# A change to a kernel

A Trainium2 kernel in raw Bass. Each change is traced through the code before it is run; then its result is given, and at the end why.

## The inputs

From the reference program:

~~~python
kernel_name = 'mk_audio_tower_d2_tok_aud1d512_r4_7bc3e2'
~~~

The reference program's inputs, by name, type and shape:

~~~text
x: float32 [64, 5000]
L0_tok_weight: float32 [16, 5000, 128]
L0_tok_bias: float32 [16, 128]
L0_tok_mask: float32 [5000, 128]
L0_attn_Wq: float32 [128, 512]
L0_attn_Wkv: float32 [128, 1024]
L0_attn_Wo: float32 [512, 128]
L0_attn_mu: float32 [2, 8, 64]
L0_attn_gamma: float32 [128]
L0_attn_beta: float32 [128]
L0_ffn_gate_w: float32 [64, 128]
L0_ffn_w1: float32 [64, 128, 128]
L0_ffn_w3: float32 [64, 128, 128]
L0_ffn_w2: float32 [64, 128, 128]
L0_ffn_sw1: float32 [128, 352]
L0_ffn_sw3: float32 [128, 352]
L0_ffn_sw2: float32 [352, 128]
L1_attn_ln1_g: float32 [128]
L1_attn_ln1_b: float32 [128]
L1_attn_Wq: float32 [128, 128]
L1_attn_bq: float32 [128]
L1_attn_Wk: float32 [128, 128]
L1_attn_bk: float32 [128]
L1_attn_Wv: float32 [128, 128]
L1_attn_bv: float32 [128]
L1_attn_Wo: float32 [128, 128]
L1_attn_bo: float32 [128]
L1_attn_ln2_g: float32 [128]
L1_attn_ln2_b: float32 [128]
L1_attn_W1: float32 [128, 512]
L1_attn_b1: float32 [512]
L1_attn_W2: float32 [512, 128]
L1_attn_b2: float32 [128]
L1_ffn_gate_w: float32 [8, 128]
L1_ffn_w1: float32 [8, 512, 128]
L1_ffn_w2: float32 [8, 128, 512]
L1_ffn_w3: float32 [8, 512, 128]
L1_ffn_sw1: float32 [512, 128]
L1_ffn_sw2: float32 [128, 512]
~~~

## The kernel

This version passes the check below. Parts that the changes do not touch are left out, as marked.

~~~python
from contextlib import ExitStack
import concourse.bass as bass
from concourse import mybir
F32 = mybir.dt.float32
F32R = mybir.dt.float32r
U32 = mybir.dt.uint32
ALU = mybir.AluOpType
ACT = mybir.ActivationFunctionType
AX = mybir.AxisListType
P = 128
S, B, D = 64, 16, 128
NT = S * B // P
ROWS = S * B
G = 5000
GT = G // P
GR = G - GT * P
NHEAD, DH = 8, 64
NC = NHEAD * DH // P
SCALE = DH ** -0.5
E0, K0 = 64, 8
SLOTS = 4
IS_CHUNKS = 3
H1, DH1 = 8, 16
# ... lines 24 to 29 stand in the diff
RING = 6
FEW = P * 3
def audio_tower(nc, a, out):
    ctx = ExitStack()
    with ctx:
        def sb(name, shape, dt=F32):
            return ctx.enter_context(nc.sbuf_tensor(name, shape, dt))
        def sem(name):
# ... lines 38 to 50 stand in the diff
        mu = sb("mu", [P, 2, NC])
        gate0 = sb("gate0", [P, E0])
# ... lines 53 to 66 left out
        H = sb("H", [P, NT, D])
        Y = sb("Y", [P, NT, D])
        XN = sb("XN", [P, NT, D])
# ... lines 70 to 74 left out
        over = ring[:].rearrange("p j n -> p (j n)")
# ... lines 76 to 85 left out
        LQ = [[sb(f"LQ{u}{n2}", [P, 2, NC, P]) for n2 in range(2)] for u in range(2)]
        RK = [[sb(f"RK{u}{n2}", [P, NC, P]) for n2 in range(2)] for u in range(2)]
        ksq = [sb(f"ksq{u}", [P, NC, P]) for u in range(2)]
        vt = [sb(f"vt{u}", [P, NHEAD * DH]) for u in range(2)]
# ... lines 90 to 96 left out
        XTh = sb("XTh", [P, ROWS], F32R)
        XTl = sb("XTl", [P, ROWS], F32R)
        few = [sb(f"few{u}", [P, FEW]) for u in range(SLOTS)]
        fewh13 = [sb(f"fewh13{u}", [P, 2 * P], F32R) for u in range(2)]
        fewl13 = [sb(f"fewl13{u}", [P, 2 * P], F32R) for u in range(2)]
        fewh2 = [sb(f"fewh2{u}", [P, P], F32R) for u in range(2)]
        fewl2 = [sb(f"fewl2{u}", [P, P], F32R) for u in range(2)]
        comb_b = [over[:, u * ROWS:(u + 1) * ROWS] for u in range(SLOTS)]
        act_s = [sb(f"act_s{u}", [P, 512]) for u in range(2)]
        act_g = [sb(f"act_g{u}", [P, 512]) for u in range(2)]
# ... lines 107 to 116 stand in the diff
        HN2 = HN
        VA = sb("VA", [P, NT, H1, DH1 + 1])
        qbd = [LQ[u][0][:].rearrange("p a c r -> p (a c) r") for u in range(2)]
        am = [LQ[u][1][:].rearrange("p a c r -> p (a c) r") for u in range(2)]
# ... lines 121 to 130 stand in the diff
            (mu[:].rearrange("p c k -> p (c k)"), a["mu_cols"]),
# ... lines 132 to 143 left out
        names = """first_loaded const_loaded tail_loaded tok_masked tok_used tok_done h0_ready fill_done va_filled ones_filled xn_ready
# ... lines 145 to 148 left out
            lmax_sub lexp comb_ready combT_done combT_copied comb_stored ht_done ht_copied
            few_loaded0 few_loaded1 few_loaded2 few_loaded3 row_loaded0 row_loaded1 row_loaded2 row_loaded3 w13h_ready w13l_ready w2h_ready w2l_ready
# ... lines 151 to 162 stand in the diff
        def steps(eng, step):
            def peeled(t):
                step(t, t % 2, lambda d: 0 <= t + d < NT)
            for t in range(-2, 2):
                peeled(t)
            with eng.Fori(1, NT // 2 - 1) as i:
                for u in range(2):
                    step(2 * i + u, u, lambda d: True)
# ... lines 171 to 186 stand in the diff
            return isinstance(w, int) and W1 <= w < W1 + C1
# ... lines 188 to 190 left out
        def _(sp):
# ... lines 192 to 196 left out
            with sp.Fori(1, GT // RING) as r:
                for j in range(RING):
                    sp.wait_ge(s["tok_used"], RING * (r - 1) + j + 1)
                    load_tile(r * RING + j, j)
            for j in range(GT % RING):
                k = GT // RING * RING + j
                sp.wait_ge(s["tok_used"], k - RING + 1)
                load_tile(k, j)
# ... lines 205 to 232 stand in the diff
                sp.dma_start(o[:, 4 * h:4 * h + 4, :], H[:, 4 * h:4 * h + 4, :]).then_inc(s["out_stored"], 16)
            sp.wait_ge(s["out_stored"], 32)
        @block.scalar
# ... lines 236 to 241 stand in the diff
                               ).then_inc(s["h0_ready"], 1)
            def attention(t, u, has):
                v = 1 - u
                if has(1):
                    act.wait_ge(s["k_done"], t + 2)
                    wait(act, "x_done", 2 * t)
                    for n2 in range(2):
                        rows = slice(S * n2, S * n2 + S)
# ... lines 250 to 253 left out
                if has(-1):
                    act.wait_ge(s["pT_done"], t)
                    wait(act, "pv_done", t - 2)
                    nc.scalar.copy(pT[v][:], bank[6][:].rearrange("p (c r) -> p c r", c=NC)).then_inc(s["pT_ready"], 1)
# ... lines 258 to 281 left out
                if has(0):
                    act.wait_ge(s["e_ready"], t + 1)
                    nc.scalar.activation(sc[u][:], sc[u][:], ACT.Exp, scale=-1.0).then_inc(s["p_exp"], 1)
            steps(act, attention)
            def copy_transposed(n, h, b, dst):
                act.wait_ge(s["tr_done"], 2 * n + h + 1)
                src = bank[b][:] if len(dst.shape) == 2 else bank[b][:].rearrange("p (t d) -> p t d", d=D)
                nc.scalar.copy(dst, src).then_inc(s["tr_copied"], 1)
            def XT_half(h):
                return XT[:, 512 * h:512 * h + 512]
            def x_high(n, h):
                act.wait_ge(s["tr_copied"], 2 * n + h + 1)
                nc.scalar.copy(XTh[:, 512 * h:512 * h + 512], XT_half(h)).then_inc(s["xth_ready"], 1)
            def logits_copy(layer, e):
                for h in range(2):
# ... lines 297 to 306 stand in the diff
                wait(act, "h_done", 2 * (w - 1))
                wait(act, "w13l_ready", w - 1)
                nc.scalar.copy(fewh13[u % 2][:], few[u][:, 0:2 * P]).then_inc(s["w13h_ready"], 1)
            def w2_high(w, u):
# ... lines 311 to 321 stand in the diff
            def hidden_high(n, m):
# ... lines 323 to 342 stand in the diff
            x_high(0, 0)
            for h in range(2):
                act.wait_ge(s["ht_done"], h + 1)
                nc.scalar.copy(HT[:, 512 * h:512 * h + 512], bank[2 + h][:]).then_inc(s["ht_copied"], 1)
            w13_high(0, 0, 0)
            copy_transposed(0, 1, 1, XT_half(1))
# ... lines 349 to 356 stand in the diff
                copy_transposed(2, h, h, XT_half(h))
                cols = slice(512 * h, 512 * h + 512)
# ... lines 359 to 377 left out
            w13_high(W1, W1 // SLOTS, W1 % SLOTS)
            for h in range(2):
# ... lines 380 to 386 stand in the diff
            def roots(n, count):
# ... lines 388 to 393 left out
            def attention(t, u, has):
                if has(2):
# ... lines 396 to 399 left out
                    wait(pool, "xT_done", t + 1)
# ... lines 401 to 413 stand in the diff
            chunks(pool, chunk, 0)
            roots(6, 4)
            for T in range(NT):
                pool.wait_ge(s["qk_ready"], 2 * (T // 4) + 1)
                wait(pool, "at_done", 2 * (T - 1))
                pool.tensor_tensor(qbd[T % 2], QT[:, P * T:P * T + P].unsqueeze(1).broadcast_to([P, H1, P]),
                                   headmask[:].unsqueeze(2).broadcast_to([P, H1, P]), ALU.mult
# ... lines 421 to 426 stand in the diff
                base, n = 0, 0
                def __call__(self, ins):
                    self.n += 1
                    ins.then_inc(s["dve_step"], 1)
                def sync(self):
                    dve.wait_ge(s["dve_step"], self.base + self.n)
                def link(self, ins):
                    self(ins)
                    self.sync()
            chain = Chain()
# ... lines 437 to 452 left out
            def normalised(dst, src, h, n, signal=None, count=0):
                dve.wait_ge(s["rstd_ready"], n)
                for T in range(4 * h, 4 * h + 4):
                    ins = dve.tensor_scalar(dst[:, T, :], src[:, T, :], mv[:, T, 0:1], rstd[:, T:T + 1],
                                            ALU.subtract, ALU.mult)
                    if signal and T == 4 * h + 3:
                        ins.then_inc(s[signal], 1)
# ... lines 460 to 462 left out
                if signal:
                    dve.wait_ge(s[signal], count)
            def half(buf, h):
                return buf[:, 4 * h:4 * h + 4, :]
            def vec(n):
                return rowvec[:, n, :].unsqueeze(1).broadcast_to([P, 4, D])
            def mask(rows, slot_ap):
# ... lines 470 to 475 stand in the diff
                    other = slice(S * (1 - n2), S * (1 - n2) + S)
# ... lines 477 to 486 left out
            for h in range(2):
                dve.wait_ge(s["h0_ready"], h + 1)
                n = stats_of(H, h)
# ... lines 490 to 495 stand in the diff
                dve.wait_ge(s["xs_ready"], NT)
                normalised(XN, Y, h, n)
                chain.link(dve.tensor_tensor(half(XN, h), half(XN, h), vec(0), ALU.mult))
                chain.link(dve.tensor_tensor(half(XN, h), half(XN, h), vec(1), ALU.add))
                dve.tensor_tensor(half(H, h), half(H, h), half(XN, h), ALU.add).then_inc(s["hsum_ready"], 1)
# ... lines 501 to 559 left out
            def x_low(layer, h):
                cols = slice(512 * h, 512 * h + 512)
                dve.wait_ge(s["xth_ready"], 2 * layer + h + 1)
# ... lines 563 to 566 left out
            TAKEN = -3.0e38
            def router0_select():
                dve.wait_ge(s["logits_copied"], 2)
# ... lines 570 to 589 stand in the diff
                chain.sync()
                for T in range(NT):
# ... lines 592 to 603 stand in the diff
                                  ).then_inc(s["w13l_ready"], 1)
# ... lines 605 to 608 left out
            def hidden(n, m, gelu):
                dve.wait_ge(s["gated_ready"], n + 1)
                dve.wait_ge(s["h_done"], n + 1)
                wait(dve, "hidh_ready", n - 1)
                wait(dve, "hidl_ready", n - 1)
                if gelu:
                    dve.tensor_copy(hid[m % 2][:], act_g[m % 2][:]).then_inc(s["hid_ready"], 1)
# ... lines 616 to 622 left out
            def chunk(w, i, u, age):
                n = 2 * w
# ... lines 625 to 631 stand in the diff
                hidden(n + 1, 2 * u + 1, is_gelu(w))
                hidden_low(n, 2 * u)
# ... lines 634 to 639 stand in the diff
            x_low(0, 1)
            router0_select()
            chunks(dve, chunk, 0)
            for h in range(2):
                dve.wait_ge(s["ht_copied"], h + 1)
                dve.wait_ge(s["y_done"], 2 * W1 - 1 + h)
# ... lines 646 to 659 left out
                dve.tensor_tensor(half(HN, h), half(HN, h), vec(3), ALU.add).then_inc(s["norm_ready"], 1)
# ... lines 661 to 691 left out
                dve.tensor_tensor(half(HN2, h), half(HN2, h), vec(5), ALU.add).then_inc(s["norm_ready"], 1)
# ... lines 693 to 716 left out
            for h in range(2):
                dve.wait_ge(s["y_done"], 2 * WEND - 1 + h)
                dve.tensor_copy(HT[:, 512 * h:512 * h + 512], bank[4 + h][:]).then_inc(s["g_ready"], 1)
# ... lines 720 to 726 stand in the diff
                return pe.matmul(bank[h][S * b2:S * b2 + S, :], src[:, B * D:B * D + S],
                                 src[:, 1024 * b2 + 512 * h:1024 * b2 + 512 * h + 512], **flags)
            def tile_products(src):
                for h in range(2):
                    for b2 in range(2):
                        mm = tok_product(src, h, b2, start=False, stop=False)
                mm.then_inc(s["tok_used"], 1)
# ... lines 734 to 760 left out
            def attention(t, u, has):
# ... lines 762 to 814 left out
                if has(-1):
                    pe.wait_ge(s["vec0_ready"], t)
                    pe.wait_ge(s["vec1_ready"], t)
                    for c in range(NC):
                        mm = pe.matmul(bank[7][:, 2 * P:3 * P], vecT[v][:, c, :, :].rearrange("p b i -> p (b i)"),
                                       wo[:, c, :], start=(c == 0), stop=(c == NC - 1))
                    mm.then_inc(s["wo_done"], 1)
# ... lines 822 to 824 left out
            def transposed(src_tile, h, b, signal="tr_done"):
                for k in range(4):
                    tr = pe.transpose(bank[b][:, P * k:P * k + P], src_tile(4 * h + k), ident[:])
                tr.then_inc(s[signal], 1)
            def XT_tile(T):
                return XT[:, P * T:P * T + P]
            def logits(gate, e, h):
                for T in range(4 * h, 4 * h + 4):
# ... lines 833 to 842 stand in the diff
            pe.wait_ge(s["norm_ready"], 1)
# ... lines 844 to 847 left out
            pe.wait_ge(s["norm_ready"], 2)
            transposed(lambda T: XN[:, T, :], 1, 1)
# ... lines 850 to 855 stand in the diff
                return pe.matmul(dst, low, x_high, start=False, stop=stop)
            def units_in(w, n, m, u, h):
                cols = slice(512 * h, 512 * h + 512)
                wait(pe, "act_ready", n - 1)
                for j in range(1 if is_gelu(w) else 2):
                    if j == 1:
                        wait(pe, "hid_ready", n - 1)
                    c = slice(P * j, P * j + P)
                    mm = three(bank[2 * j + m % 2][:], fewh13[u % 2][:, c], fewl13[u % 2][:, c], XTh[:, cols], XTl[:, cols],
                               True, True)
                    if is_gelu(w) or j == 1:
                        mm.then_inc(s["h_done"], 1)
                    else:
                        mm.then_inc(s["h1_done"], 1)
# ... lines 870 to 875 left out
            def chunk(w, i, u, age):
                n, m = 2 * w, 2 * u
                pe.wait_ge(s["w13l_ready"], w + 1)
                if age == 0:
                    pe.wait_ge(s["xtl_ready"], 2 if w == 0 else 4)
                units_in(w, n, m, u, 0)
                if age == 2:
                    unit_out(w - 2, n - 3, m - 3, isinstance(w, int) and w in (2, W1 + 2), False)
                units_in(w, n + 1, m + 1, u, 1)
                if age:
                    unit_out(w - 1, n - 2, m - 2, age == 1, False)
                if is_last(w):
                    unit_out(w - 1, n - 1, m - 1, False, False)
# ... lines 889 to 897 stand in the diff
            for h in range(2):
                transposed(XT_tile, h, h)
            def rows_product(h, b, bias, terms, signal):
                pe.matmul(bank[b][:], onesrow[:, 0:P], bvob2[:, bias, :].unsqueeze(1).broadcast_to([1, 4, D]),
                          start=True, stop=True)
                for T in range(4 * h, 4 * h + 4):
                    for left, right in terms(T):
                        mm = pe.matmul(bank[b][:, D * (T % 4):D * (T % 4) + D], left, right, start=False,
                                       stop=True, skip_group_check=True)
                mm.then_inc(s[signal], 1)
            for h in range(2):
                pe.wait_ge(s["norm_ready"], 3 + h)
# ... lines 910 to 967 left out
            for h in range(2):
                pe.wait_ge(s["norm_ready"], 7 + h)
# ... lines 970 to 973 left out
            chunks(pe, chunk, 1)
# ... lines 975 to 980 stand in the diff
    from concourse.bass_utils import run_bass_kernel_spmd as run
# ... lines 982 to 984 left out
    arrays = {"tok_main": tok[:GT * P].reshape(GT, P, TOKW), "tok_tail": tok[GT * P:]}
# ... lines 986 to 988 left out
    arrays["headones"] = (p[:, None] // S == p[None, :] // S).astype(np.float32)
# ... lines 990 to 995 stand in the diff
              "L1_attn_ln1_b", "L1_attn_ln2_g", "L1_attn_ln2_b", "L1_attn_Wq", "L1_attn_Wk", "L1_attn_Wv",
              "L1_attn_Wo", "L1_attn_W1", "L1_attn_W2"):
        arrays[n] = x[n]
    for n in ("L1_attn_bq", "L1_attn_bk"):
        arrays[n] = x[n].reshape(D, 1)
    for n in ("L1_attn_bv", "L1_attn_bo", "L1_attn_b2"):
        arrays[n] = x[n].reshape(1, D)
# ... lines 1003 to 1007 left out
    few0 = np.zeros((IS_CHUNKS + E0, P, 3, P), np.float32)
# ... lines 1009 to 1014 left out
    few0[IS_CHUNKS:, :, 0] = x["L0_ffn_w1"]
# ... lines 1016 to 1027 stand in the diff
    a = {n: nc.dram_tensor(f"in_{n}", v.shape, F32, kind="ExternalInput").ap() for n, v in arrays.items()}
# ... lines 1029 to 1032 left out
~~~

## The check

Each version is built for the chip and then run in the instruction-level simulator with its race detector on. The run must end, and the outputs must be finite and agree with the reference within bounds. A version can fail by a data race, a semaphore race, a deadlock, NaN or inf, wrong values, a read of memory that it has not written, or a refusal by the build. The simulator fills memory that was never written with NaN and refuses most reads of bytes that still belong to an earlier tile.

## Change 1, to the kernel above

~~~diff
--- before.py
+++ after.py
@@ -24,6 +24,7 @@
 FF = 512
 E1, I1 = 8, 512
 C1 = I1 // P
+MT = (ROWS - E1) // P + E1
 EPS = 1e-5
 DEN_MIN = 1e-6
 TOKW = B * D + S + D
@@ -38,13 +39,19 @@
             return ctx.enter_context(nc.semaphore(name))
         bank = [ctx.enter_context(nc.psum_tensor(f"bank{i}", [P, 512], F32)) for i in range(8)]
         comb_rows0 = nc.dram_tensor("comb_rows0", [E0, ROWS], F32).ap()
-        comb_rows1 = nc.dram_tensor("comb_rows1", [E1 * C1, ROWS], F32).ap()
+        x_grouped = nc.dram_tensor("x_grouped", [MT * P, D], F32).ap()
+        y_grouped = nc.dram_tensor("y_grouped", [MT * P, D], F32).ap()
         ident = sb("ident", [P, P])
         headones = sb("headones", [P, P])
         causal = sb("causal", [P, P])
         headmask = sb("headmask", [P, H1])
         iota8 = sb("iota8", [P, E1])
         onesrow = sb("onesrow", [1, 512])
+        before_p = sb("before_p", [P, P])
+        allones = sb("allones", [P, P])
+        before_e = sb("before_e", [P, E1, E1])
+        steps128 = sb("steps128", [P, MT])
+        row_id = sb("row_id", [P, 1])
         wq = sb("wq", [P, NHEAD * DH])
         wkv = sb("wkv", [P, 2 * NHEAD * DH])
         wo = sb("wo", [P, NC, D])
@@ -107,10 +114,9 @@
         hid = [sb(f"hid{u}", [P, 512]) for u in range(2)]
         hidh = [sb(f"hidh{u}", [P, 512], F32R) for u in range(4)]
         hidl = [sb(f"hidl{u}", [P, 512], F32R) for u in range(4)]
-        lg = sb("lg", [P, NT, E0])
-        lgr = sb("lgr", [P, NT, E0])
-        comb = sb("comb", [P, NT, E0])
-        combT = sb("combT", [E0, ROWS])
+        lg, lgr = (vt[u][:].rearrange("p (t e) -> p t e", e=E0) for u in range(2))
+        comb = ksq[0][:].rearrange("p c r -> p (c r)").rearrange("p (t e) -> p t e", e=E0)
+        combT = LQ[1][0][0:E0, :, :, :].rearrange("p a c r -> p (a c r)")
         mx = sb("mx", [P, NT, 8])
         mxi = sb("mxi", [P, NT, 8], U32)
         rs8 = sb("rs8", [P, NT])
@@ -121,10 +127,40 @@
         den = sb("den", [P, NT, H1])
         rden = sb("rden", [P, NT, H1])
         AO = XN
+        onehot = sb("onehot", [P, NT, E1])
+        rank = sb("rank", [P, NT, E1])
+        counts = sb("counts", [P, E1])
+        cmp8 = sb("cmp8", [P, E1, NT])
+        full = sb("full", [P, E1])
+        base = sb("base", [P, E1])
+        ends = sb("ends", [P, E1])
+        cmp_e = sb("cmp_e", [P, MT, E1])
+        tile_e = sb("tile_e", [P, MT])
+        place = sb("place", [P, NT])
+        place_i = sb("place_i", [P, NT], U32)
+        wrow_i = sb("wrow_i", [P, MT], U32)
+        places = [0]
+        def region(n):
+            places[0] += n
+            return over[:, places[0] - n:places[0]]
+        e13 = [region(2 * I1) for u in range(2)]
+        e2 = [region(C1 * D) for u in range(2)]
+        e13h = [XTh[:], sb("e13h1", [P, 2 * I1], F32R)[:]]
+        e13l = [XTl[:], sb("e13l1", [P, 2 * I1], F32R)[:]]
+        e2h = [hidh[2 + u][:] for u in range(2)]
+        e2l = [hidl[2 + u][:] for u in range(2)]
+        xgh = [fewh2[u][:] for u in range(2)]
+        xgl = [fewl2[u][:] for u in range(2)]
+        assert places[0] <= 10 * ROWS
+        places[0] = 11 * ROWS
+        xg = [region(D) for u in range(2)]
+        yg = [region(D) for u in range(2)]
         bias0, bias1 = (LQ[u][0][0:1, :, :, :].rearrange("p a c r -> p (a c r)") for u in range(2))
         consts = [
             (onesrow[:], a["onesrow"]),
             (bias0, a["tok_bias_row"][:, 0:B * D // 2]), (bias1, a["tok_bias_row"][:, B * D // 2:]),
+            (before_p[:], a["before_p"]), (allones[:], a["allones"]), (steps128[:], a["steps128"]),
+            (before_e[:].rearrange("p e f -> p (e f)"), a["before_e"]), (row_id[:], a["row_id"]),
             (ident[:], a["ident"]), (headones[:], a["headones"]),
             (wq[:], a["L0_attn_Wq"]), (wkv[:], a["L0_attn_Wkv"]),
             (wo[:], a["L0_attn_Wo"].rearrange("(c p) d -> p c d", p=P)),
@@ -151,12 +187,15 @@
             h1_done h_done act_ready gated_ready hid_ready hidh_ready hidl_ready y_done g_ready
             qk1_done erq_ready qk_ready v1_done va_ready qbd_ready at_done am_ready
             num_done ao_ready wo1_done x2_ready ff1_done ft_ready ff2_done
+            onehot_ready rank_done places_ready rows_cleared cleared rows_scattered
+            e13_loaded0 e13_loaded1 e2_loaded0 e2_loaded1 xg_loaded0 xg_loaded1 e13h_ready e13l_ready e2h_ready
+            e2l_ready xgT_done xgh_ready xgl_ready s1_done s3_done silu_ready hs_ready hsT_done hsh_ready hsl_ready
+            yg_done yg_ready yg_stored0 yg_stored1 y_gathered shared_done shared_added
             out_ready out_stored""".split()
         s = {n: sem(n) for n in names}
         tok_loaded = [sem(f"tok_loaded{j}") for j in range(RING)]
         W1 = IS_CHUNKS + E0
-        WEND = W1 + C1 + E1 * C1
-        FIRST_ROUTED = (IS_CHUNKS, W1 + C1)
+        WEND = W1 + C1
         def wait(eng, name, value):
             if not isinstance(value, int) or value > 0:
                 eng.wait_ge(s[name], value)
@@ -171,16 +210,29 @@
             for t in range(NT - 2, NT + 1):
                 peeled(t)
         def chunks(eng, body, layer):
-            first, end = ((0, W1), (W1, WEND))[layer]
-            loop0 = -(-(FIRST_ROUTED[layer] + 1) // SLOTS)
-            loop1 = end // SLOTS
-            for w in range(first, SLOTS * loop0):
-                body(w, w // SLOTS, w % SLOTS, min(w - first, 2))
-            with eng.Fori(loop0, loop1) as i:
+            if layer == 1:
+                for w in range(W1, WEND):
+                    body(w, w // SLOTS, w % SLOTS, min(w - W1, 2))
+                return
+            for w in range(SLOTS):
+                body(w, 0, w, min(w, 2))
+            with eng.Fori(1, W1 // SLOTS) as i:
                 for u in range(SLOTS):
                     body(SLOTS * i + u, i, u, 2)
-            for w in range(SLOTS * loop1, end):
+            for w in range(W1 // SLOTS * SLOTS, W1):
                 body(w, w // SLOTS, w % SLOTS, 2)
+        def routed(eng, step):
+            def peeled(t):
+                step(t, t % 2, lambda d: 0 <= t + d < MT)
+            for t in range(-1, 4):
+                peeled(t)
+            with eng.Fori(2, (MT - 1) // 2) as i:
+                for u in range(2):
+                    step(2 * i + u, u, lambda d: True)
+            for t in range((MT - 1) // 2 * 2, MT + 2):
+                peeled(t)
+        def slot_loads(t, u):
+            return 16 * (t // 2 + 1) if isinstance(t, int) else 8 * (t - u) + 16
         def is_last(w):
             return isinstance(w, int) and w + 1 in (W1, WEND)
         def is_gelu(w):
@@ -205,28 +257,35 @@
             sp.wait_ge(s["tok_used"], GT // RING * RING - RING + GT % RING + 1)
             sp.dma_start(tail, a["tok_tail"]).then_inc(s["tail_loaded"], 16)
             def load_chunk(w, i, u, age, layer):
-                few_dram, rows = (a["few0"], comb_rows0) if layer == 0 else (a["few1"], comb_rows1)
-                base = 0 if layer == 0 else W1
+                few_dram, first = ((a["few0"], 0), (a["few1"], W1))[layer]
                 wait(sp, "w2l_ready", w - 3)
-                sp.dma_start(few[u][:], few_dram[bass.ds(w - base, 1), :, :].rearrange("e p n -> (e p) n")
+                sp.dma_start(few[u][:], few_dram[bass.ds(w - first, 1), :, :].rearrange("e p n -> (e p) n")
                              ).then_inc(s[f"few_loaded{u}"], 16)
+                if layer == 1:
+                    return
                 wait(sp, "gated_ready", 2 * (w - 3))
                 if isinstance(w, int) and w == 0:
                     sp.wait_ge(s["tok_done"], 2)
-                if isinstance(w, int) and w == W1:
-                    sp.wait_ge(s["ff2_done"], 2)
-                if isinstance(w, int) and w < FIRST_ROUTED[layer]:
+                if isinstance(w, int) and w < IS_CHUNKS:
                     row = a["ones_row"].partition_broadcast(P)
                 else:
-                    first = FIRST_ROUTED[layer]
-                    if isinstance(w, int) and w == first:
-                        sp.wait_ge(s["combT_copied"], 2 * layer + 2)
-                        sp.dma_start(rows, combT[0:rows.shape[0], :]).then_inc(s["comb_stored"], 16)
-                        sp.wait_ge(s["comb_stored"], 16 * (layer + 1))
-                    row = rows[bass.ds(w - first, 1), :].rearrange("a n -> (a n)").partition_broadcast(P)
+                    if isinstance(w, int) and w == IS_CHUNKS:
+                        sp.wait_ge(s["combT_copied"], 2)
+                        sp.dma_start(comb_rows0, combT).then_inc(s["comb_stored"], 16)
+                        sp.wait_ge(s["comb_stored"], 16)
+                    row = comb_rows0[bass.ds(w - IS_CHUNKS, 1), :].rearrange("a n -> (a n)").partition_broadcast(P)
                 sp.dma_start(comb_b[u], row).then_inc(s[f"row_loaded{u}"], 16)
             for layer in range(2):
                 chunks(sp, lambda *k: load_chunk(*k, layer), layer)
+            def grouped(t, u, has):
+                if has(1):
+                    wait(sp, "xgT_done", t)
+                    sp.dma_start(xg[1 - u], x_grouped[bass.ds(P * (t + 1), P), :]).then_inc(s[f"xg_loaded{1 - u}"], 16)
+                if has(-2):
+                    sp.wait_ge(s["yg_ready"], t - 1)
+                    sp.dma_start(y_grouped[bass.ds(P * (t - 2), P), :], yg[u]).then_inc(s[f"yg_stored{u}"], 16)
+            sp.wait_ge(s["rows_scattered"], 16 * NT)
+            routed(sp, grouped)
             o = out.rearrange("(t s) b d -> (s b) t d", s=P // B)
             for h in range(2):
                 sp.wait_ge(s["out_ready"], h + 1)
@@ -236,6 +295,9 @@
         def _(act):
             for n, (dst, src) in enumerate(consts):
                 act.dma_start(dst, src).then_inc(s["first_loaded" if n < N_FIRST else "const_loaded"], 16)
+            act.wait_ge(s["rows_cleared"], 1)
+            act.dma_start(x_grouped.rearrange("(t p) d -> p t d", p=P), Y[:, 0:1, :].broadcast_to([P, MT, D])
+                          ).then_inc(s["cleared"], 16)
             for h in range(2):
                 act.wait_ge(s["tok_done"], h + 1)
                 nc.scalar.copy(H[:, 4 * h:4 * h + 4, :], bank[h][:].rearrange("p (t d) -> p t d", d=D)
@@ -297,10 +359,10 @@
                     act.wait_ge(s["logits_done"], 2 * layer + h + 1)
                     nc.scalar.copy(lg[:, 4 * h:4 * h + 4, 0:e], bank[6 + h][:, 0:4 * e].rearrange(
                         "p (t e) -> p t e", e=e)).then_inc(s["logits_copied"], 1)
-            def comb_transposed(layer, n):
+            def comb_transposed():
                 for h in range(2):
-                    act.wait_ge(s["combT_done"], 2 * layer + h + 1)
-                    nc.scalar.copy(combT[0:n, 512 * h:512 * h + 512], bank[6 + h][0:n, :]
+                    act.wait_ge(s["combT_done"], h + 1)
+                    nc.scalar.copy(combT[:, 512 * h:512 * h + 512], bank[6 + h][0:E0, :]
                                    ).then_inc(s["combT_copied"], 1)
             def w13_high(w, i, u):
                 act.wait_ge(s[f"few_loaded{u}"], 16 * (i + 1))
@@ -311,11 +373,8 @@
                 wait(act, "y_done", 2 * (w - 1))
                 wait(act, "w2l_ready", w - 1)
                 nc.scalar.copy(fewh2[u % 2][:], few[u][:, 2 * P:]).then_inc(s["w2h_ready"], 1)
-            def activate(n, m, gelu, gelu_units):
-                if gelu:
-                    act.wait_ge(s["h_done"], n + 1)
-                else:
-                    act.wait_ge(s["h1_done"], n + 1 - gelu_units)
+            def activate(n, m, gelu):
+                act.wait_ge(s["h_done" if gelu else "h1_done"], n + 1)
                 wait(act, "gated_ready", n - 1)
                 nc.scalar.activation(act_s[m % 2][:], bank[m % 2][:], ACT.Gelu if gelu else ACT.Silu
                                      ).then_inc(s["act_ready"], 1)
@@ -323,20 +382,18 @@
                 act.wait_ge(s["hid_ready"], n + 1)
                 wait(act, "y_done", n - 3)
                 nc.scalar.copy(hidh[m % 4][:], hid[m % 2][:]).then_inc(s["hidh_ready"], 1)
-            def chunk(w, i, u, age, gelu_units):
+            def chunk(w, i, u, age):
                 n = 2 * w
                 if not is_last(w):
                     w13_high(w + 1, i + (u + 1) // SLOTS, (u + 1) % SLOTS)
-                activate(n, 2 * u, is_gelu(w), gelu_units)
+                activate(n, 2 * u, is_gelu(w))
                 if age:
                     hidden_high(n - 1, 2 * u - 1)
-                activate(n + 1, 2 * u + 1, is_gelu(w), gelu_units)
+                activate(n + 1, 2 * u + 1, is_gelu(w))
                 hidden_high(n, 2 * u)
                 w2_high(w, u)
                 if isinstance(w, int) and w == 1:
-                    comb_transposed(0, E0)
-                if isinstance(w, int) and w == W1 + 1:
-                    comb_transposed(1, E1 * C1)
+                    comb_transposed()
                 if is_last(w):
                     hidden_high(n + 1, 2 * u + 1)
             copy_transposed(0, 0, 0, XT_half(0))
@@ -349,8 +406,8 @@
             x_high(0, 1)
             logits_copy(0, E0)
             act.wait_ge(s["lmax_sub"], 1)
-            nc.scalar.activation(comb[:], comb[:], ACT.Exp).then_inc(s["lexp"], 1)
-            chunks(act, lambda *k: chunk(*k, gelu_units=0), 0)
+            nc.scalar.activation(comb, comb, ACT.Exp).then_inc(s["lexp"], 1)
+            chunks(act, chunk, 0)
             for h in range(2):
                 copy_transposed(1, h, h, H[:, 4 * h:4 * h + 4, :])
             for h in range(2):
@@ -380,7 +437,36 @@
                 copy_transposed(5, h, h, XT_half(h))
                 x_high(5, h)
             logits_copy(1, E1)
-            chunks(act, lambda *k: chunk(*k, gelu_units=2 * C1), 1)
+            chunks(act, chunk, 1)
+            def grouped(t, u, has):
+                v = 1 - u
+                if has(-2):
+                    act.wait_ge(s["hsT_done"], t - 1)
+                    wait(act, "yg_done", t - 3)
+                    nc.scalar.copy(hidh[u][:], bank[4][:]).then_inc(s["hsh_ready"], 1)
+                if has(0):
+                    act.wait_ge(s["s1_done"], t + 1)
+                    wait(act, "hs_ready", t - 1)
+                    nc.scalar.activation(act_s[u][:], bank[2 * u][:], ACT.Silu).then_inc(s["silu_ready"], 1)
+                if has(1):
+                    act.wait_ge(s[f"e13_loaded{v}"], slot_loads(t + 1, v))
+                    wait(act, "s3_done", t)
+                    wait(act, "e13l_ready", t)
+                    nc.scalar.copy(e13h[v], e13[v]).then_inc(s["e13h_ready"], 1)
+                if has(-2):
+                    act.wait_ge(s["yg_done"], t - 1)
+                    if has(-4):
+                        act.wait_ge(s[f"yg_stored{u}"], slot_loads(t - 4, u))
+                    nc.scalar.copy(yg[u], bank[5][:, 0:D]).then_inc(s["yg_ready"], 1)
+                if has(1):
+                    act.wait_ge(s["xgT_done"], t + 2)
+                    nc.scalar.copy(xgh[v], bank[6][:, 0:P]).then_inc(s["xgh_ready"], 1)
+                if has(0):
+                    act.wait_ge(s[f"e2_loaded{u}"], slot_loads(t, u))
+                    wait(act, "yg_done", t - 1)
+                    wait(act, "e2l_ready", t - 1)
+                    nc.scalar.copy(e2h[u], e2[u]).then_inc(s["e2h_ready"], 1)
+            routed(act, grouped)
         @block.gpsimd
         def _(pool):
             pool.memset(neg_half[:], -0.5).then_inc(s["fill_done"], 1)
@@ -401,13 +487,17 @@
                     pool.tensor_copy(xs[u][:], XN[:, bass.ds(t + 2, 1), :].rearrange("p a d -> p (a d)")
                                      ).then_inc(s["xs_ready"], 1)
             def chunk(w, i, u, age):
-                pool.wait_ge(s[f"row_loaded{u}"], 16 * (i + 1))
+                if not is_gelu(w):
+                    pool.wait_ge(s[f"row_loaded{u}"], 16 * (i + 1))
                 for h in range(2):
                     n = 2 * w + h
                     pool.wait_ge(s["act_ready"], n + 1)
                     wait(pool, "hid_ready", n - 1)
-                    pool.tensor_tensor(act_g[h][:], act_s[h][:], comb_b[u][:, 512 * h:512 * h + 512], ALU.mult
-                                       ).then_inc(s["gated_ready"], 1)
+                    if is_gelu(w):
+                        pool.tensor_copy(act_g[h][:], act_s[h][:]).then_inc(s["gated_ready"], 1)
+                    else:
+                        pool.tensor_tensor(act_g[h][:], act_s[h][:], comb_b[u][:, 512 * h:512 * h + 512], ALU.mult
+                                           ).then_inc(s["gated_ready"], 1)
             roots(0, 2)
             steps(pool, attention)
             roots(2, 4)
@@ -421,6 +511,31 @@
                                    ).then_inc(s["qbd_ready"], 1)
             roots(10, 4)
             chunks(pool, chunk, 1)
+            pool.wait_ge(s["places_ready"], 2)
+            pool.wait_ge(s["cleared"], 16)
+            pool.wait_ge(s["norm_ready"], 8)
+            for T in range(NT):
+                pool.indirect_dma_start(x_grouped, bass.IndirectOffsetOnAxis(ap=place_i[:, T:T + 1], axis=0),
+                                        XN[:, T, :], None).then_inc(s["rows_scattered"], 16)
+            def expert_rows(t, dst, src, signal):
+                pool.indirect_dma_start(dst, None, src, bass.IndirectOffsetOnAxis(ap=wrow_i[:, t:t + 1], axis=0)
+                                        ).then_inc(s[signal], 16)
+            for t in range(-1, MT):
+                u, v = t % 2, (t + 1) % 2
+                if t + 1 < MT:
+                    wait(pool, "e13l_ready", t)
+                    expert_rows(t + 1, e13[v], a["expert13"], f"e13_loaded{v}")
+                    wait(pool, "e2l_ready", t)
+                    expert_rows(t + 1, e2[v], a["expert2"], f"e2_loaded{v}")
+                if t >= 0:
+                    pool.wait_ge(s["e2h_ready"], t + 1)
+                    pool.tensor_tensor(e2l[u], e2[u], e2h[u].bitcast(F32), ALU.subtract).then_inc(s["e2l_ready"], 1)
+            for t in (MT - 2, MT - 1):
+                pool.wait_ge(s[f"yg_stored{t % 2}"], slot_loads(t, t % 2))
+            for T in range(NT):
+                pool.indirect_dma_start(Y[:, T, :], None, y_grouped,
+                                        bass.IndirectOffsetOnAxis(ap=place_i[:, T:T + 1], axis=0)
+                                        ).then_inc(s["y_gathered"], 16)
         @block.vector
         def _(dve):
             class Chain:
@@ -470,6 +585,7 @@
                 w = slot_ap[:, 0:B * D].rearrange("p (b d) -> p b d", d=D)
                 m = slot_ap[:, B * D + S:].unsqueeze(1).broadcast_to([rows, B, D])
                 dve.tensor_tensor(w, w, m, ALU.mult).then_inc(s["tok_masked"], 1)
+            dve.memset(Y[:, 0, :], 0.0).then_inc(s["rows_cleared"], 1)
             dve.memset(VA[:].rearrange("p t h d -> p (t h d)"), 1.0).then_inc(s["va_filled"], 1)
             for u in range(2):
                 for n2 in range(2):
@@ -490,6 +606,7 @@
             for h in range(2):
                 normalised(XN, H, h, n - 1 + h, "xn_ready", h + 1)
             dve.wait_ge(s["const_loaded"], N_CONSTS)
+            dve.wait_ge(s["cleared"], 16)
             before = chain.n
             roots0 = []
             def output_added(h, n):
@@ -570,20 +687,20 @@
                 for T in range(NT):
                     chain(dve.max(mx[:, T, :], lg[:, T, :]))
                 chain.sync()
-                dve.tensor_tensor(comb[:], lg[:], mx[:, :, 0:1].broadcast_to([P, NT, E0]), ALU.subtract
+                dve.tensor_tensor(comb, lg, mx[:, :, 0:1].broadcast_to([P, NT, E0]), ALU.subtract
                                   ).then_inc(s["lmax_sub"], 1)
                 for T in range(NT):
                     chain(dve.match_replace(lgr[:, T, :], mx[:, T, :], lg[:, T, :], TAKEN))
                 chain.sync()
-                chain.link(dve.tensor_scalar(lgr[:], lgr[:], TAKEN, None, ALU.is_equal))
+                chain.link(dve.tensor_scalar(lgr, lgr, TAKEN, None, ALU.is_equal))
             def router0_weights():
                 dve.wait_ge(s["lexp"], 1)
-                chain.link(dve.tensor_tensor(comb[:], comb[:], lgr[:], ALU.mult))
-                chain.link(dve.tensor_reduce(rs8[:], comb[:], AX.X, ALU.add))
+                chain.link(dve.tensor_tensor(comb, comb, lgr, ALU.mult))
+                chain.link(dve.tensor_reduce(rs8[:], comb, AX.X, ALU.add))
                 chain.link(dve.reciprocal(rs8[:], rs8[:]))
-                dve.tensor_tensor(comb[:], comb[:], rs8[:].unsqueeze(2).broadcast_to([P, NT, E0]), ALU.mult
+                dve.tensor_tensor(comb, comb, rs8[:].unsqueeze(2).broadcast_to([P, NT, E0]), ALU.mult
                                   ).then_inc(s["comb_ready"], 1)
-            def router1():
+            def router1_select():
                 dve.wait_ge(s["logits_copied"], 4)
                 for T in range(NT):
                     chain(dve.max(mx[:, T, :], lg[:, T, 0:E1]))
@@ -592,12 +709,32 @@
                     chain(dve.max_index(mxi[:, T, :], mx[:, T, :], lg[:, T, 0:E1]))
                 chain.sync()
                 chain.link(dve.tensor_copy(rs8[:], mxi[:, :, 0]))
-                chain.link(dve.tensor_tensor(lgr[:, :, 0:E1], iota8[:].unsqueeze(1).broadcast_to([P, NT, E1]),
-                                             rs8[:].unsqueeze(2).broadcast_to([P, NT, E1]), ALU.is_equal))
-                for c in range(C1):
-                    ins = dve.tensor_copy(comb[:, :, 0:E1 * C1].rearrange("p t (e c) -> p t e c", c=C1)[:, :, :, c],
-                                          lgr[:, :, 0:E1])
-                ins.then_inc(s["comb_ready"], 1)
+                dve.tensor_tensor(onehot[:], iota8[:].unsqueeze(1).broadcast_to([P, NT, E1]),
+                                  rs8[:].unsqueeze(2).broadcast_to([P, NT, E1]), ALU.is_equal
+                                  ).then_inc(s["onehot_ready"], 1)
+            def router1_places():
+                dve.wait_ge(s["rank_done"], 2)
+                chain.link(dve.tensor_reduce(counts[:], bank[7][:, 0:NT * E1].rearrange("p (t e) -> p e t", e=E1),
+                                             AX.X, ALU.add))
+                chain.link(dve.tensor_tensor(cmp8[:], counts[:].unsqueeze(2).broadcast_to([P, E1, NT]),
+                                             steps128[:, 0:NT].unsqueeze(1).broadcast_to([P, E1, NT]), ALU.is_gt))
+                chain.link(dve.tensor_reduce(full[:], cmp8[:], AX.X, ALU.add))
+                chain.link(dve.tensor_tensor(cmp8[:, :, 0:E1], before_e[:],
+                                             full[:].unsqueeze(1).broadcast_to([P, E1, E1]), ALU.mult))
+                chain.link(dve.tensor_reduce(base[:], cmp8[:, :, 0:E1], AX.X, ALU.add))
+                chain.link(dve.tensor_tensor(rank[:], bank[6][:, 0:NT * E1].rearrange("p (t e) -> p t e", e=E1),
+                                             base[:].unsqueeze(1).broadcast_to([P, NT, E1]), ALU.add))
+                chain.link(dve.tensor_tensor(rank[:], rank[:], onehot[:], ALU.mult))
+                chain.link(dve.tensor_reduce(place[:], rank[:], AX.X, ALU.add))
+                dve.tensor_copy(place_i[:], place[:]).then_inc(s["places_ready"], 1)
+                chain.link(dve.scalar_tensor_tensor(out=ends[:], in0=full[:], scalar=float(P), in1=base[:],
+                                                    op0=ALU.mult, op1=ALU.add))
+                chain.link(dve.tensor_tensor(cmp_e[:], steps128[:].unsqueeze(2).broadcast_to([P, MT, E1]),
+                                             ends[:].unsqueeze(1).broadcast_to([P, MT, E1]), ALU.is_ge))
+                chain.link(dve.tensor_reduce(tile_e[:], cmp_e[:], AX.X, ALU.add))
+                chain.link(dve.tensor_scalar(tile_e[:], tile_e[:], float(E1 - 1), float(P), ALU.min, ALU.mult))
+                dve.tensor_scalar(wrow_i[:], tile_e[:], row_id[:, 0:1], None, ALU.add
+                                  ).then_inc(s["places_ready"], 1)
             def w13_low(w, u):
                 dve.wait_ge(s["w13h_ready"], w + 1)
                 dve.tensor_tensor(fewl13[u % 2][:], few[u][:, 0:2 * P], fewh13[u % 2][:].bitcast(F32), ALU.subtract
@@ -625,7 +762,7 @@
                 if not is_last(w):
                     w13_low(w + 1, (u + 1) % SLOTS)
                 if isinstance(w, int) and w == W1:
-                    router1()
+                    router1_select()
                 hidden(n, 2 * u, is_gelu(w))
                 if age:
                     hidden_low(n - 1, 2 * u - 1)
@@ -634,6 +771,8 @@
                 w2_low(w, u)
                 if isinstance(w, int) and w == 0:
                     router0_weights()
+                if isinstance(w, int) and w == W1:
+                    router1_places()
                 if is_last(w):
                     hidden_low(n + 1, 2 * u + 1)
             w13_low(0, 0)
@@ -720,7 +859,36 @@
             for h in range(2):
                 dve.wait_ge(s["tr_done"], 2 * 6 + h + 1)
                 dve.tensor_tensor(half(H, h), half(H, h), bank[h][:].rearrange("p (t d) -> p t d", d=D), ALU.add
-                                  ).then_inc(s["out_ready"], 1)
+                                  ).then_inc(s["shared_added"], 1)
+            def grouped(t, u, has):
+                v = 1 - u
+                if has(-2):
+                    dve.wait_ge(s["hsh_ready"], t - 1)
+                    dve.tensor_tensor(hidl[u][:], bank[4][:], hidh[u][:].bitcast(F32), ALU.subtract
+                                      ).then_inc(s["hsl_ready"], 1)
+                if has(0):
+                    dve.wait_ge(s["silu_ready"], t + 1)
+                    dve.wait_ge(s["s3_done"], t + 1)
+                    wait(dve, "hsT_done", t - 1)
+                    dve.tensor_tensor(hid[u][:], bank[2 * u + 1][:], act_s[u][:], ALU.mult).then_inc(s["hs_ready"], 1)
+                if has(1):
+                    dve.wait_ge(s["e13h_ready"], t + 2)
+                    dve.tensor_tensor(e13l[v], e13[v], e13h[v].bitcast(F32), ALU.subtract
+                                      ).then_inc(s["e13l_ready"], 1)
+                    dve.wait_ge(s["xgh_ready"], t + 2)
+                    dve.tensor_tensor(xgl[v], bank[6][:, 0:P], xgh[v].bitcast(F32), ALU.subtract
+                                      ).then_inc(s["xgl_ready"], 1)
+            routed(dve, grouped)
+            for h in range(2):
+                for T in range(4 * h, 4 * h + 4):
+                    dve.wait_ge(s["y_gathered"], 16 * (T + 1))
+                    dve.wait_ge(s["shared_added"], 2)
+                    ins = dve.tensor_tensor(H[:, T, :], H[:, T, :], Y[:, T, :], ALU.add)
+                    if T % 4 == 3:
+                        ins.then_inc(s["out_ready"], 1)
+                    else:
+                        chain(ins)
+                chain.sync()
         @block.tensor
         def _(pe):
             def tok_product(src, h, b2, **flags):
@@ -833,10 +1001,10 @@
                     k = e * (T % 4)
                     mm = pe.matmul(bank[6 + h][:, k:k + e], XT_tile(T), gate[:], start=True, stop=True)
                 mm.then_inc(s["logits_done"], 1)
-            def comb_transposed(e, layer):
-                pe.wait_ge(s["comb_ready"], layer + 1)
+            def comb_transposed():
+                pe.wait_ge(s["comb_ready"], 1)
                 for T in range(NT):
-                    mm = pe.matmul(bank[6 + T // 4][0:e, P * (T % 4):P * (T % 4) + P], comb[:, T, 0:e], ident[:],
+                    mm = pe.matmul(bank[6 + T // 4][0:E0, P * (T % 4):P * (T % 4) + P], comb[:, T, :], ident[:],
                                    start=True, stop=True)
                     if T % 4 == 3:
                         mm.then_inc(s["combT_done"], 1)
@@ -850,6 +1018,16 @@
             for h in range(2):
                 pe.wait_ge(s["tr_copied"], h + 1)
                 logits(gate0, E0, h)
+            def ranks():
+                pe.wait_ge(s["onehot_ready"], 1)
+                chosen = onehot[:].rearrange("p t e -> p (t e)")
+                n = NT * E1
+                pe.matmul(bank[6][:, 0:n], before_p[:], chosen, start=True, stop=True)
+                for k in range(1, NT):
+                    mm = pe.matmul(bank[6][:, E1 * k:n], allones[:], chosen[:, 0:n - E1 * k], start=False, stop=True,
+                                   skip_group_check=True)
+                mm.then_inc(s["rank_done"], 1)
+                pe.matmul(bank[7][:, 0:n], allones[:], chosen, start=True, stop=True).then_inc(s["rank_done"], 1)
             def three(dst, high, low, x_high, x_low, start, stop):
                 pe.matmul(dst, high, x_high, start=start, stop=False)
                 pe.matmul(dst, high, x_low, start=False, stop=False)
@@ -889,9 +1067,9 @@
                     unit_out(w, n, m, False, True)
                     unit_out(w, n + 1, m + 1, False, True)
                 if isinstance(w, int) and w == 1:
-                    comb_transposed(E0, 0)
-                if isinstance(w, int) and w == W1 + 1:
-                    comb_transposed(E1 * C1, 1)
+                    comb_transposed()
+                if isinstance(w, int) and w == W1:
+                    ranks()
             pe.wait_ge(s["ht_copied"], 2)
             chunks(pe, chunk, 0)
             pe.wait_ge(s["g_ready"], 2)
@@ -975,6 +1153,42 @@
             for h in range(2):
                 pe.wait_ge(s["g_ready"], 3 + h)
                 transposed(lambda T: HT[:, P * T:P * T + P], h, h)
+            def grouped(t, u, has):
+                v = 1 - u
+                if has(0):
+                    pe.wait_ge(s["xgl_ready"], t + 1)
+                    pe.wait_ge(s["e13l_ready"], t + 1)
+                    wait(pe, "silu_ready", t - 1)
+                    for j in range(2):
+                        if j == 1:
+                            wait(pe, "hs_ready", t - 1)
+                        c = slice(I1 * j, I1 * j + I1)
+                        pe.matmul(bank[2 * u + j][:], xgh[u], e13h[u][:, c], start=True, stop=False)
+                        pe.matmul(bank[2 * u + j][:], xgh[u], e13l[u][:, c], start=False, stop=False)
+                        pe.matmul(bank[2 * u + j][:], xgl[u], e13h[u][:, c], start=False, stop=True
+                                  ).then_inc(s[("s1_done", "s3_done")[j]], 1)
+                if has(-2):
+                    pe.wait_ge(s["hsl_ready"], t - 1)
+                    pe.wait_ge(s["e2l_ready"], t - 1)
+                    wait(pe, "yg_ready", t - 2)
+                    for c in range(C1):
+                        k = slice(P * c, P * c + P)
+                        pe.matmul(bank[5][:, 0:D], hidh[u][:, k], e2h[u][:, k], start=(c == 0), stop=False)
+                        pe.matmul(bank[5][:, 0:D], hidh[u][:, k], e2l[u][:, k], start=False, stop=False)
+                        mm = pe.matmul(bank[5][:, 0:D], hidl[u][:, k], e2h[u][:, k], start=False, stop=(c == C1 - 1))
+                    mm.then_inc(s["yg_done"], 1)
+                if has(1):
+                    pe.wait_ge(s[f"xg_loaded{v}"], slot_loads(t + 1, v))
+                    wait(pe, "xgl_ready", t + 1)
+                    pe.transpose(bank[6][:, 0:P], xg[v], ident[:]).then_inc(s["xgT_done"], 1)
+                if has(-1):
+                    pe.wait_ge(s["hs_ready"], t)
+                    wait(pe, "hsl_ready", t - 1)
+                    for c in range(C1):
+                        mm = pe.transpose(bank[4][:, P * c:P * c + P], hid[v][:, P * c:P * c + P], ident[:])
+                    mm.then_inc(s["hsT_done"], 1)
+            pe.wait_ge(s["shared_added"], 2)
+            routed(pe, grouped)
 def kernel(**inputs):
     import numpy as np
     import concourse.bacc as bacc
@@ -990,6 +1204,12 @@
     arrays["causal"] = ((p[:, None] // B == p[None, :] // B) & (p[:, None] <= p[None, :])).astype(np.float32)
     arrays["headmask"] = (p[:, None] // DH1 == np.arange(H1)[None, :]).astype(np.float32)
     arrays["iota8"] = np.tile(np.arange(E1, dtype=np.float32), (P, 1))
+    arrays["before_p"] = (p[:, None] < p[None, :]).astype(np.float32)
+    arrays["allones"] = np.ones((P, P), np.float32)
+    e = np.arange(E1)
+    arrays["before_e"] = np.tile((P * (e[None, :] < e[:, None])).astype(np.float32).reshape(1, -1), (P, 1))
+    arrays["steps128"] = np.tile(P * np.arange(MT, dtype=np.float32), (P, 1))
+    arrays["row_id"] = p[:, None].astype(np.float32)
     arrays["onesrow"] = np.ones((1, 512), np.float32)
     arrays["ones_row"] = np.ones(ROWS, np.float32)
     for n in ("L0_attn_Wq", "L0_attn_Wkv", "L0_attn_Wo", "L0_attn_gamma", "L0_attn_beta", "L1_attn_ln1_g",
@@ -1016,12 +1236,12 @@
     few0[IS_CHUNKS:, :, 1] = x["L0_ffn_w3"]
     few0[IS_CHUNKS:, :, 2] = x["L0_ffn_w2"]
     arrays["few0"] = few0.reshape(-1, P, FEW)
-    few1 = np.zeros((E1 * C1 + C1, P, 3, P), np.float32)
-    few1[C1:, :, 0] = x["L1_ffn_w1"].reshape(E1 * C1, P, D).transpose(0, 2, 1)
-    few1[C1:, :, 1] = x["L1_ffn_w3"].reshape(E1 * C1, P, D).transpose(0, 2, 1)
-    few1[C1:, :, 2] = x["L1_ffn_w2"].reshape(E1, D, C1, P).transpose(0, 2, 3, 1).reshape(E1 * C1, P, D)
-    few1[:C1, :, 0] = x["L1_ffn_sw1"].reshape(C1, P, D).transpose(0, 2, 1)
-    few1[:C1, :, 2] = x["L1_ffn_sw2"].reshape(D, C1, P).transpose(1, 2, 0)
+    few1 = np.zeros((C1, P, 3, P), np.float32)
+    few1[:, :, 0] = x["L1_ffn_sw1"].reshape(C1, P, D).transpose(0, 2, 1)
+    few1[:, :, 2] = x["L1_ffn_sw2"].reshape(D, C1, P).transpose(1, 2, 0)
+    arrays["expert13"] = np.concatenate([x["L1_ffn_w1"].transpose(0, 2, 1), x["L1_ffn_w3"].transpose(0, 2, 1)],
+                                        axis=2).reshape(E1 * D, 2 * I1)
+    arrays["expert2"] = x["L1_ffn_w2"].reshape(E1, D, C1, P).transpose(0, 3, 2, 1).reshape(E1 * P, C1 * D)
     arrays["few1"] = few1.reshape(-1, P, FEW)
     arrays = {n: np.ascontiguousarray(v) for n, v in arrays.items()}
     nc = bacc.Bacc("TRN2", target_bir_lowering=False, num_devices=1)
~~~

### Trace

1. Hunks in order.
   - MT = (1024-8)//128 + 8 = 15. DRAM x_grouped and y_grouped are [1920,128]. New constants are before_p, allones, before_e, steps128 and row_id.
   - lg and lgr move onto vt, comb onto ksq[0], combT onto LQ[1][0].
   - New routing tiles. e13, e2, xg and yg are cut from `over`. e13h/e13l slot 0 use XTh/XTl, e2h/e2l use hidh/hidl[2:4], xgh/xgl use fewh2/fewl2.
   - New semaphores; WEND = 15; chunks rewritten; `routed` and `slot_loads` added.
   - SP: load_chunk trimmed; xg loads and yg stores added.
   - ACT: clear of x_grouped, a simpler comb_transposed, a grouped stage.
   - Pool: gelu copy, scatter, expert gathers, e2l, final gathers `y_gathered`.
   - DVE: Y memset, select/places, grouped, final adds.
   - PE: ranks (banks 6, 7), grouped (banks 0 to 6).
   - Host arrays for the experts.

2. Regions and space. `over` has 6*2240 = 13440 columns. e13 takes 0..2048, e2 2048..3072, xg 11264..11520, yg 11520..11776. All lie inside. The first 3072 columns overlie comb_b[0..2], last read by Pool in layer 0. Pool issues the gathers after `places_ready` 2, which follows DVE's layer-1 work and therefore those reads. Removed tiles total 3*2048 + 4096 = 10240 bytes per partition; the added ones total about 10.9 KB, so growth is under 1 KB.

3. Is Y's zero row overwritten while the clear DMA reads it? DVE does `dve.memset(Y[:, 0, :], 0.0).then_inc(s["rows_cleared"], 1)`. ACT waits 1 and sends the broadcast to all 15 tiles. `dve.wait_ge(s["cleared"], 16)` stands before the attention section. Pool also waits `cleared` 16 before scattering. The clear is ordered on both sides in the printed lines.

4. Aliases. vt holds 512 columns = 8*64, ksq 4*128 = 512, LQ 2*4*128 = 1024. combT is written by ACT at w = 1, stored at w = 3, and SP waits `comb_stored` 16 before the row loads that Pool waits on; Pool writes qbd[1] afterwards. That order holds.

5. Layer-1 chunks are w = 11..14, slots 3, 0, 1, 2, with i = 2, 3, 3, 3. For w = 11, slot 3 has had loads 3, 7 and 11, so 48 = 16*(2+1). Layer 0 still runs 0..3, the loop for 4..7, then 8..10. The gelu branch of Pool no longer waits for a row, and no row is loaded. Counts agree.

6. Ranks. The first matmul into bank 6 starts the group over all 64 columns; k = 1..7 adds tile T-k's totals with start=False into columns 8k..63. This gives the exclusive rank. Bank 7 is a separate group. Both banks held logits already copied before `onehot_ready`. `base` is 128 times the tiles of earlier experts, `place` is below 1920, and `wrow_i` = 128e + p is at most 1023. expert13 and expert2 both have 1024 rows in that order. Each DVE link waits before the dependent step. The scatter source is XN; whether HN2 names the same bytes depends on left-out lines, so that point stays open.

7. Reused operands in the first routed trips.
   - t = -1: ACT writes e13h[0] = XTh after its last hidden_high, which waited for `hid_ready`, which follows the last `h_done`. PE's XTh reads are finished.
   - XTl is written by DVE, which itself waited for `h_done`.
   - fewh2 and hidh[2] are written after ACT waits `xgT_done` 1, issued by PE after `shared_added` 2. These are closed.

8. Middle trip t = 4, u = 0. PE computes tile 4 into banks 0 and 1 after `silu_ready` 3 and `hs_ready` 3, so tile 2 has been read. Bank 4 takes tile 3's transposes after `hsl_ready` 3, bank 5 waits `yg_ready` 2, and bank 6 waits `xgl_ready` 5. ACT's yg[0] write waits `yg_stored0` >= slot_loads(0,0) = 16. Pool has already issued tile 5's loads before waiting `e2h_ready` 5, so the stages do not block each other.

9. DMA counts per slot. Is any load semaphore shared by two transfers in flight? e13_loaded0 and e13_loaded1 are split by slot; the load of t+1 waits `e13l_ready` t, which implies the same slot's former load landed and was consumed. xg_loaded and yg_stored are likewise split. `rows_scattered` has eight DMAs in flight, but its only wait is 16*8 = 128, the full total. Last trip: Pool waits yg_stored1 >= 112 and yg_stored0 >= 128, seven and eight stores. These are exact.

10. The final gathers. Pool issues, with no wait between them, `for T in range(NT): pool.indirect_dma_start(Y[:, T, :], None, y_grouped, ...).then_inc(s["y_gathered"], 16)`. DVE runs `dve.wait_ge(s["y_gathered"], 16 * (T + 1))` and then reads Y[:, T, :].
    Does 16 mean gather 0 has landed? Up to eight gathers are in flight on one semaphore. The Trainium skill, in DMA: Bandwidth & Descriptors, states that a DMA's 16 increments come from engines finishing independently, and that with two DMAs in flight on one semaphore a wait for 16*(k+1) can pass before DMA k has landed, since the later one's early completions fill the count.
    At T = 0, the value 16 can be 15 from gather 0 and 1 from gather 1. At T = 3, 64 can include parts of gathers 4 to 7. Only T = 7, at 128, is unambiguous.

11. Could another line order gather T before DVE's read? The other wait beside it is `shared_added` 2, which concerns H. Nothing on Pool waits between gathers, and they are not gated by DVE's progress: the `yg_stored` waits precede all eight. No printed line closes the question. The waits at T = 0..6 can be met by different sets of increments.

12. Weighing. Buffer reuse, bank order, space and per-slot counts close; XN as scatter source is unresolved. The seven intermediate waits on `y_gathered` are ambiguous by construction on every run, whatever the timing, and this is what a semaphore check reports. Reading Y early is the data consequence of the same fault. The forecast is a semaphore race at the `y_gathered` waits.

Verdict before the run: it fails with a semaphore race (chance of passing: 9 in 100).

### Result

The version failed with a semaphore race.

~~~text
SemaphoreRace: DVE (I-2740) waits for semaphore $220 y_gathered >= 16, which can be met by Pool (I-1561) (incremented it to 16) and also by Pool (I-1582) (incremented it to 128): on hardware the wait may pass after either.
~~~

## Trying a fix

Steps 10 and 11 found this fault. The message names the DVE wait I-2740 for y_gathered >= 16, met by Pool's I-1561 or by I-1582, which reached 128. The repair can count all eight gathers; the full total does so with one changed line and no new semaphore.

~~~diff
--- before.py
+++ after.py
@@ -882,5 +882,5 @@
             for h in range(2):
                 for T in range(4 * h, 4 * h + 4):
-                    dve.wait_ge(s["y_gathered"], 16 * (T + 1))
+                    dve.wait_ge(s["y_gathered"], 16 * NT)
                     dve.wait_ge(s["shared_added"], 2)
                     ins = dve.tensor_tensor(H[:, T, :], H[:, T, :], Y[:, T, :], ALU.add)
~~~

Eight gathers give 8 * 16 = 128, so a wait for 128 has one set of increments that meets it, and every row of Y has landed before the first add. Pool's gathers wait for nothing that follows these adds, so no deadlock arises. Space and other counts stay as they were. The remaining risk is a fault hidden so far, chiefly wrong values if XN is not the scatter source that the left-out lines prepare. Chance of passing: 85 in 100.

The patched version passed the check.

The run confirms that the full total removes the ambiguity; the patched version was not run on a chip. The patch cures the fault: 128 cannot be reached before all eight gathers have landed. It gives up the overlap of the first adds, and of the first half's output store, with the later gathers. The other new count shared by DMAs that can be in flight together, `rows_scattered`, already has a full-total wait, so it needs no mending. The forecast's remaining risk, XN as scatter source, did not show.

## Why change 1 failed

The deciding rule comes from the Trainium skill, DMA: Bandwidth & Descriptors: the engines of one DMA finish independently, so a later DMA's increments can fill an earlier one's count, and stale reads were observed on trn2 in a test program. A chip could therefore add a Y tile not yet landed; this kernel was not run on one. Before the change these lines had nothing to protect: the routed gathers and their semaphore came with it.

The trace in hindsight. The forecast was right. Steps 10 and 11 decided it.

Steps 1 and 5 have false numbers. Step 1 says "WEND = 15" and step 5 "w = 11..14" with "i = 2, 3, 3, 3". With `E0, K0 = 64, 8`, W1 is 3 + 64 = 67 and WEND is 71. Layer 1 is w = 67..70, slots 3, 0, 1, 2, i = 16, 17, 17, 17; slot 3 then has 17 loads, 272 = 16*(16+1). "the loop for 4..7, then 8..10" should be 4..63, then 64..66. The counts still agree.

Step 6 left XN as scatter source open over unprinted lines; the patched version keeps that scatter and passes, which settles it for the simulator.

To carry over. When several DMAs without waits between them increment one semaphore, check that every wait on it asks for the full total of all that can be in flight. A wait for a partial count does not show that the earliest of them has landed. Where one of them must be waited for alone, give it a semaphore of its own, or order the later DMAs after that wait.
